# A change to a kernel

A Trainium2 kernel in Tile for eight cores. Each change is traced through the code before it is run; then its result is given, and at the end why.

## The inputs

From the reference program:

~~~python
kernel_name = 'mk_xattn_ffn_d1_seqx_r4_1bff6b'
~~~

The reference program's inputs, by name, type and shape, before any split over the cores:

~~~text
x: bfloat16 [4, 512, 512]
ctx_2048: bfloat16 [4, 512, 512]
L0_xattn_Wq: bfloat16 [512, 512]
L0_xattn_Wk: bfloat16 [512, 512]
L0_xattn_Wv: bfloat16 [512, 512]
L0_ffn_Wr: bfloat16 [512, 7]
L0_ffn_br: bfloat16 [7]
L0_ffn_gate_bias: bfloat16 [7]
L0_ffn_Wup: bfloat16 [7, 512, 512]
L0_ffn_bup: bfloat16 [7, 512]
L0_ffn_Wgate: bfloat16 [7, 512, 512]
L0_ffn_bgate: bfloat16 [7, 512]
L0_ffn_Wdown: bfloat16 [7, 512, 512]
L0_ffn_bdown: bfloat16 [7, 512]
L0_ffn_Wsu: bfloat16 [512, 512]
L0_ffn_bsu: bfloat16 [512]
L0_ffn_Wsg: bfloat16 [512, 512]
L0_ffn_bsg: bfloat16 [512]
L0_ffn_Wsd: bfloat16 [512, 512]
L0_ffn_bsd: bfloat16 [512]
~~~

## The kernel

This version passes the check below.

~~~python
import contextlib
import ml_dtypes
import numpy as np
import concourse.bass as bass
import concourse.tile as tile
from concourse import mybir
from concourse.libnrt import PhysicalAddress, get_dma_mask_from_physical, logical_to_physical_core_id
BF = mybir.dt.bfloat16
F32 = mybir.dt.float32
AF = mybir.ActivationFunctionType
OP = mybir.AluOpType
AX = mybir.AxisListType
P = 128
NT = 2
NE = 7
IF_E = 2
FLAG_AT = 128.5
def input_shard_spec():
    return {
        "x": (("core_a", "core_b"), "hbm", None),
        "ctx_2048": (("core_a", "core_b"), None, None),
    }
def kernel(tc, ins, outs):
    nc = tc.nc
    out = outs[0]
    x_in = ins["x"][0]
    ctx_in = ins["ctx_2048"][0]
    ar = np.arange(P)
    c1 = np.zeros((P, 140), np.float32)
    c1[:, 0:P] = np.eye(P)
    c1[ar, P + ar // 16] = 1.0
    c1[ar, 136 + ar // 16 % 4] = 1.0
    c1_d = nc.inline_tensor(c1)
    c2 = np.zeros((P, 384), np.float32)
    c2[:, 0:128] = ar[:, None] < ar[None, :]
    c2[:, 128:256] = 1.0
    c2[:, 256:384] = ar[None, :]
    c2_d = nc.inline_tensor(c2.astype(ml_dtypes.bfloat16))
    es = contextlib.ExitStack()
    with es:
        es.enter_context(tc.manual_schedule())
        cpool = es.enter_context(tc.sbuf_pool(name="const", bufs=1))
        wpool = es.enter_context(tc.sbuf_pool(name="w", bufs=1))
        work = es.enter_context(tc.sbuf_pool(name="work", bufs=2))
        psM = es.enter_context(tc.psum_pool(name="psM", bufs=2))
        psP = es.enter_context(tc.psum_pool(name="psP", bufs=1))
        ea = es.enter_context(contextlib.ExitStack())
        apool = ea.enter_context(tc.sbuf_pool(name="attn", bufs=1))
        awork = ea.enter_context(tc.sbuf_pool(name="awork", bufs=2))
        psS_cm = tc.psum_pool(name="psS", bufs=1)
        psS = psS_cm.__enter__()
        def C(shape, dt, name):
            return cpool.tile(shape, dt, name=name)
        xt = C([P, NT, 512], BF, "xt")
        nc.sync.dma_start(out=xt[:], in_=x_in.rearrange("(t p) d -> p t d", p=P))
        cst = C([P, 140], F32, "cst")
        nc.scalar.dma_start(out=cst[:], in_=c1_d[:, :])
        Wq, Wk, Wv = ins["L0_xattn_Wq"], ins["L0_xattn_Wk"], ins["L0_xattn_Wv"]
        ctxT = apool.tile([P, 4, 512], BF, name="ctxT")
        wkK = [apool.tile([P, 4, P], BF, name=f"wkK{i}") for i in range(4)]
        wV = [apool.tile([P, 4, 256], BF, name=f"wV{i}") for i in range(2)]
        wq = [apool.tile([P, 4, P], BF, name="wq0"), apool.tile([P, 4, 384], BF, name="wq1")]
        nc.sync.dma_start_transpose(out=ctxT[:], in_=ctx_in)
        nc.sync.dma_start_transpose(out=wkK[0][:], in_=Wk[0:256:2, :])
        nc.sync.dma_start_transpose(out=wq[0][:], in_=Wq[0:P, :])
        nc.sync.dma_start_transpose(out=wkK[1][:], in_=Wk[256:512:2, :])
        nc.sync.dma_start_transpose(out=wV[0][:], in_=Wk[1:512:2, :])
        nc.sync.dma_start_transpose(out=wq[1][:], in_=Wq[P:512, :])
        nc.sync.dma_start_transpose(out=wkK[2][:], in_=Wv[0:256:2, :])
        nc.sync.dma_start_transpose(out=wkK[3][:], in_=Wv[256:512:2, :])
        nc.sync.dma_start_transpose(out=wV[1][:], in_=Wv[1:512:2, :])
        nc.scalar.preload_act_table_set("natural_log_exp_and_others")
        wu, wg, wd = [], [], []
        for e in range(8):
            for lst, nm, snm in ((wu, "L0_ffn_Wup", "L0_ffn_Wsu"), (wg, "L0_ffn_Wgate", "L0_ffn_Wsg"), (wd, "L0_ffn_Wdown", "L0_ffn_Wsd")):
                t = wpool.tile([P, 4, 512], BF, name=f"{nm}{e}")
                src = ins[snm][:, :] if e == 0 else ins[nm][e - 1]
                nc.sync.dma_start(out=t[:], in_=src.rearrange("(t p) i -> p t i", p=P))
                lst.append(t)
        zer = C([P, 512], BF, "zer")
        selw = C([P, 168], BF, "selw")
        beps = C([P, 2], F32, "beps")
        Vp = apool.tile([P, 4, 32, 17], BF, name="Vp")
        nc.vector.memset(zer[:], 0.0)
        nc.vector.memset(selw[:], 0.0)
        nc.vector.memset(beps[:, 0:1], 1e-6)
        nc.vector.memset(beps[:, 1:2], 1e-5)
        nc.gpsimd.memset(Vp[:, :, :, 16:17], 1.0)
        def mtile(shape, dt, name):
            return psM.tile(shape, dt, name=name, tag="M")
        def warm(n, t=None):
            t = t if t is not None else mtile([P, 512], F32, "warm")
            while n > 0:
                c = min(n, 512)
                nc.tensor.matmul(t[:, 0:c], zer[:, 0:P], zer[:, 0:c], start=True, stop=True)
                n -= c
        Sb = [psS.tile([P, 2, 2, 256], F32, name=f"S{i}") for i in range(2)]
        pvb = [psP.tile([P, 512], F32, name=f"pv{i}") for i in range(2)]
        def bank(b):
            return Sb[b // 2][:, b % 2, :, :].rearrange("p a b -> p (a b)")
        warm(10 * 512, pvb[1])
        ident = C([P, P], BF, "ident")
        selT = C([48, 6, P], BF, "selT")
        def build_selT():
            nc.vector.tensor_copy(selT[:].rearrange("p c (g i) -> p (c g) i", i=16), cst[0:48, 0:48].unsqueeze(2).to_broadcast([48, 48, 16]))
        st = work.tile([P, NT, 6], F32, name="lnst")
        mv = work.tile([P, NT, 2], F32, name="lnmv")
        for t in range(NT):
            nc.vector.bn_stats(st[:, t, :], xt[:, t, :])
        for t in range(NT):
            nc.vector.bn_aggr(mv[:, t, :], st[:, t, :])
        rs1 = work.tile([P, NT], F32, name="rs1")
        nc.scalar.activation(rs1[:], mv[:, :, 1], AF.Ln, bias=beps[:, 1:2])
        nc.scalar.activation(rs1[:], rs1[:], AF.Exp, scale=-0.5)
        nc.vector.tensor_copy(ident[:], cst[:, 0:P])
        wr = C([P, 4, NE], BF, "wr")
        nc.gpsimd.dma_start(out=wr[:], in_=ins["L0_ffn_Wr"].rearrange("(t p) e -> p t e", p=P))
        brow = C([16, 512], BF, "brow")
        nc.gpsimd.dma_start(out=brow[0:1, :], in_=ins["L0_ffn_bsu"][None, :])
        nc.gpsimd.dma_start(out=brow[1:8, :], in_=ins["L0_ffn_bup"][:, :])
        nc.gpsimd.dma_start(out=brow[8:9, :], in_=ins["L0_ffn_bsg"][None, :])
        nc.gpsimd.dma_start(out=brow[9:16, :], in_=ins["L0_ffn_bgate"][:, :])
        bd = C([8, 512], BF, "bd")
        nc.gpsimd.dma_start(out=bd[0:7, :], in_=ins["L0_ffn_bdown"][:, :])
        nc.gpsimd.dma_start(out=bd[7:8, :], in_=ins["L0_ffn_bsd"][None, :])
        gb = C([P, 2, NE], BF, "gb")
        nc.gpsimd.dma_start(out=gb[:, 0, :], in_=ins["L0_ffn_br"][None, :].to_broadcast([P, NE]))
        nc.gpsimd.dma_start(out=gb[:, 1, :], in_=ins["L0_ffn_gate_bias"][None, :].to_broadcast([P, NE]))
        cst2 = C([P, 384], BF, "cst2")
        nc.gpsimd.dma_start(out=cst2[:], in_=c2_d[:, :])
        xnT = apool.tile([P, 4, 256], BF, name="xnT")
        xn = [awork.tile([P, 512], BF, name="xn", tag="xn") for _ in range(NT)]
        for t in range(NT):
            nc.vector.tensor_scalar(xn[t][:], xt[:, t, :], mv[:, t, 0:1], rs1[:, t:t + 1], op0=OP.subtract, op1=OP.mult)
        def xn_tr(t, eng):
            pt = mtile([P, 4, P], BF, "pt")
            for k in range(4):
                nc.tensor.transpose(pt[:, k, :], xn[t][:, k * P:(k + 1) * P], ident[:])
            eng(xnT[:, :, t * P:(t + 1) * P], pt[:])
        KT = [apool.tile([P, 512], BF, name=f"KT{j}") for j in range(4)]
        Qm = {}
        kr, qr, sk, sq, pks, psss, rsbs, prs = {}, {}, {}, {}, {}, {}, {}, {}
        def k_mm(j, k, dst=None):
            if k == 0:
                pks[j] = dst if dst is not None else mtile([P, 512], F32, "pk")[:]
            nc.tensor.matmul(pks[j], wkK[j][:, k, :], ctxT[:, k, :], start=(k == 0), stop=(k == 3))
        def k_ev(j, eng=None):
            kr[j] = awork.tile([P, 512], BF, name="kr", tag="kr", bufs=3)
            sk[j] = awork.tile([P, 512], BF, name="sk", tag="sk", bufs=2)
            (eng or nc.vector.tensor_copy)(kr[j][:], pks[j])
            (nc.gpsimd if j else nc.vector).tensor_tensor(sk[j][:], kr[j][:], kr[j][:], op=OP.mult)
        def q_mm(j, k, dst=None):
            if k == 0:
                pks[("q", j)] = dst if dst is not None else mtile([P, 256], F32, "pq")[:]
            lw = wq[0][:, k, :] if j == 0 else wq[1][:, k, (j - 1) * P:j * P]
            nc.tensor.matmul(pks[("q", j)], lw, xnT[:, k, :], start=(k == 0), stop=(k == 3))
        def q_ev(j, act=False):
            pq = pks[("q", j)]
            qr[j] = awork.tile([P, 256], BF, name="qr", tag="qr", bufs=3)
            sq[j] = awork.tile([P, 256], BF, name="sq", tag="sq", bufs=2)
            if act:
                nc.scalar.activation(sq[j][:], pq, AF.Square)
                nc.scalar.copy(qr[j][:], pq)
            else:
                nc.vector.tensor_copy(qr[j][:], pq)
                nc.vector.tensor_tensor(sq[j][:], qr[j][:], qr[j][:], op=OP.mult)
        def ssq_mm(j, c, dst=None):
            if c == 0:
                psss[j] = dst if dst is not None else mtile([P, P], F32, "pss")[:]
            src = sk[j][:, c * P:(c + 1) * P] if c < 4 else sq[j][:, (c - 4) * P:(c - 3) * P]
            nc.tensor.matmul(psss[j], selw[:, 40 - 8 * c:168 - 8 * c], src, start=(c == 0), stop=(c == 5))
        def rsq(j):
            rsbs[j] = awork.tile([48, P], BF, name="rsb", tag="rsb")
            rs = awork.tile([48, P], F32, name="rs", tag="rs", bufs=1)
            nc.scalar.activation(rs[:], psss[j][0:48, :], AF.Ln, bias=beps[0:48, 0:1])
            nc.scalar.activation(rsbs[j][:], rs[:], AF.Exp, scale=-0.5)
        def bcast(j, dst, c):
            nc.tensor.matmul(dst, selT[0:48, c, :], rsbs[j][:], start=True, stop=True)
        def scale_mm(j):
            b = prs[("b", j)] = mtile([P, 512], F32, "pra")
            for c in range(4):
                bcast(j, b[:, c * P:(c + 1) * P], c)
        def scale_mm2(j, dst=None):
            a = prs[j] = dst if dst is not None else mtile([P, 256], F32, "prb")[:]
            for c in (4, 5):
                bcast(j, a[:, (c - 4) * P:(c - 3) * P], c)
        def kt_ev(j, c0=0, c1_=512):
            nc.vector.tensor_tensor(KT[j][:, c0:c1_], kr[j][:, c0:c1_], prs[("b", j)][:, c0:c1_], op=OP.mult)
        def qm_ev(j, Ts, act=False):
            T0, T1 = Ts[0], Ts[-1] + 1
            if T0 == 0:
                Qm[j] = apool.tile([P, NT, 4, P], BF, name="Qm", tag="Qm", bufs=2)
            nc.vector.tensor_tensor(qr[j][:, T0 * P:T1 * P], qr[j][:, T0 * P:T1 * P], prs[j][:, T0 * P:T1 * P], op=OP.mult)
            for m in range(4):
                if act and m >= 2:
                    nc.scalar.activation(Qm[j][:, T0, m, :], qr[j][:, T0 * P:T1 * P], AF.Copy, scale=cst[:, 136 + m:137 + m])
                    continue
                nc.vector.tensor_scalar(Qm[j][:, T0:T1, m, :], qr[j][:, T0 * P:T1 * P].rearrange("p (t q) -> p t q", q=P), cst[:, 136 + m:137 + m], None, op0=OP.mult)
        pvhs = {}
        def v_mm(half, mt, k, dst=None):
            if k == 0:
                pvhs[(half, mt)] = dst if dst is not None else mtile([P, 256], F32, "pvh")
            nc.tensor.matmul(pvhs[(half, mt)][:, 0:256], ctxT[:, k, mt * P:(mt + 1) * P], wV[half][:, k, :], start=(k == 0), stop=(k == 3))
        def v_ev(half, mt, eng=None):
            (eng or nc.vector.tensor_copy)(Vp[:, mt, half * 16:half * 16 + 16, 0:16], pvhs[(half, mt)][:, 0:256].rearrange("p (h d) -> p h d", d=16))
        def u_k(j):
            return [(512, lambda k=k: k_mm(j, k)) for k in range(4)] + [(0, lambda: k_ev(j))]
        def u_q(j):
            return [(256, lambda k=k: q_mm(j, k)) for k in range(4)] + [(0, lambda: q_ev(j))]
        def u_v(half, mt):
            return [(256, lambda k=k: v_mm(half, mt, k)) for k in range(4)] + [(0, lambda: v_ev(half, mt))]
        def u_ssq(j):
            return [(128, lambda c=c: ssq_mm(j, c)) for c in range(6)] + [(0, lambda: deferred.append(lambda: rsq(j)))]
        def u_scale(j):
            return [(512, lambda: scale_mm(j)), (0, lambda: kt_ev(j)), (256, lambda: scale_mm2(j)), (0, lambda: qm_ev(j, (0, 1)))]
        x2 = C([P, NT, 512], F32, "x2")
        xh = [C([P, 512], BF, f"xh{t}") for t in range(NT)]
        x2T = [C([P, 4, P], BF, f"x2T{t}") for t in range(NT)]
        order = [(T, j) for j in range(4) for T in range(NT)]
        steps = [(T, j, mt) for (T, j) in order for mt in range(4)]
        pps, pvt = {}, {}
        def emit_S(i):
            T, j, mt = steps[i]
            for g in range(2):
                nc.tensor.matmul(Sb[i % 2][:, g, :, :].rearrange("p a b -> p (a b)"), KT[j][64 * g:64 * g + 64, mt * P:(mt + 1) * P],
                                 Qm[j][64 * g:64 * g + 64, T, :, :], start=True, stop=True)
        def emit_exp(i):
            pps[i] = awork.tile([P, 2, 4, P], BF, name="pp", tag="pp", bufs=3)
            nc.scalar.activation(pps[i][:].rearrange("p a b q -> p (a b q)"), Sb[i % 2][:].rearrange("p a b q -> p (a b q)"), AF.Exp, scale=0.25)
        def emit_PV(i):
            T, j, mt = steps[i]
            if (T, j // 2) not in pvt:
                pvt[(T, j // 2)] = pvb[T]
                nc.tensor.matmul(pvt[(T, j // 2)][:], zer[:, 0:P], zer[:], start=True, stop=False, skip_group_check=True)
            pv = pvt[(T, j // 2)]
            for g in range(2):
                for m in range(4):
                    h = 8 * j + 4 * g + m
                    nc.tensor.matmul(pv[:, (h % 16) * 17:(h % 16) * 17 + 17], pps[i][:, g, m, :], Vp[:, mt, h, :], start=False, stop=False, skip_group_check=True)
        st2 = [C([P, 4, 6], F32, f"st2_{t}") for t in range(NT)]
        xhl = [apool.tile([P, 2, 512], BF, name=f"xhl{t}") for t in range(NT)]
        nst = [0, 0]
        rza = C([P, NT, 32], F32, "rza")
        def post(T, c0, w, hi_eng=None):
            nh, h0 = w // 16, c0 // 16 % 16
            hs = slice(c0, c0 + w)
            pvv = pvb[T][:, h0 * 17:(h0 + nh) * 17].rearrange("p (h c) -> p h c", c=17)
            rz = rza[:, T, c0 // 16:c0 // 16 + nh]
            ns = nst[T]
            nst[T] += 1
            x2s, hi = x2[:, T, hs], xhl[T][:, 0, hs]
            return [
                lambda: nc.vector.reciprocal(rz, pvv[:, :, 16]),
                lambda: nc.vector.tensor_tensor(x2s.rearrange("p (h d) -> p h d", d=16), pvv[:, :, 0:16], rz.unsqueeze(2).to_broadcast([P, nh, 16]), op=OP.mult),
                lambda: nc.vector.tensor_tensor(x2s, x2s, xt[:, T, hs], op=OP.add),
                lambda: (hi_eng or nc.vector.tensor_copy)(hi, x2s),
                lambda: nc.vector.bn_stats(st2[T][:, ns, :], x2s),
                lambda: nc.vector.tensor_tensor(xhl[T][:, 1, hs], x2s, hi, op=OP.subtract),
            ]
        gx = {}
        def gate_tr(T, ks, eng):
            pt = mtile([P, 4, P], BF, "ptg")
            n_ = 2 * len(ks)
            for i, k in enumerate(ks):
                for hl in range(2):
                    nc.tensor.transpose(pt[:, 2 * i + hl, :], xhl[T][:, hl, k * P:(k + 1) * P], ident[:])
            g = work.tile([P, n_, P], BF, name="gx", tag=f"gx{n_}", bufs=4 if n_ == 2 else 2)
            for i, k in enumerate(ks):
                gx[(T, k)] = g[:, 2 * i:2 * i + 2, :]
            eng(g[:, 0:n_, :], pt[:, 0:n_, :])
        mv2, rs2, nmr, pgs, tgb = {}, {}, {}, {}, {}
        def ln2_stat(T):
            mv2[T] = work.tile([P, 2], F32, name="mv2", tag="mv2")
            nc.vector.bn_aggr(mv2[T][:], st2[T][:, 0:nst[T], :].rearrange("p a b -> p (a b)"))
        def ln2_rstd(T):
            rs2[T] = work.tile([P, 1], F32, name="rs2", tag="rs2")
            nc.scalar.activation(rs2[T][:], mv2[T][:, 1:2], AF.Ln, bias=beps[:, 1:2])
            nc.scalar.activation(rs2[T][:], rs2[T][:], AF.Exp, scale=-0.5)
        def ln2_nmr(T, eng=None):
            nmr[T] = work.tile([P, 1], F32, name="nmr", tag="nmr")
            (eng or nc.vector).tensor_scalar(nmr[T][:], mv2[T][:, 0:1], rs2[T][:], -1.0, op0=OP.mult, op1=OP.mult)
        def ln2_apply(T):
            nc.scalar.activation(xh[T][:], x2[:, T, :], AF.Identity, scale=rs2[T][:], bias=nmr[T][:])
        def ln2_apply_v(T):
            nc.vector.tensor_scalar(xh[T][:], x2[:, T, :], mv2[T][:, 0:1], rs2[T][:], op0=OP.subtract, op1=OP.mult)
        def ln2_tr(T, eng):
            pt = mtile([P, 4, P], BF, "pt2")
            for k in range(4):
                nc.tensor.transpose(pt[:, k, :], xh[T][:, k * P:(k + 1) * P], ident[:])
            eng(x2T[T][:], pt[:])
        csum, gbs = C([P, NE], F32, "csum"), C([P, NE], F32, "gbs")
        def gate_off(T, i, eng):
            if i == 0:
                tgb[T] = work.tile([P, 2, NE], F32, name="tgb", tag="tgb")
            if eng is nc.gpsimd:
                eng.tensor_scalar(tgb[T][:, i, :], csum[:], nmr[T][:], None, op0=OP.mult)
                eng.tensor_tensor(tgb[T][:, i, :], tgb[T][:, i, :], (gbs, gb[:, 0])[i][:], op=OP.add)
                return
            eng.scalar_tensor_tensor(tgb[T][:, i, :], csum[:], nmr[T][:], (gbs, gb[:, 0])[i][:], op0=OP.mult, op1=OP.add)
        def gate_mm(T, ks=(0, 1, 2, 3)):
            if 0 in ks:
                pgs[T] = mtile([P, 8], F32, "pg")
            for k in ks:
                for hl in range(2):
                    nc.tensor.matmul(pgs[T][:, 0:NE], gx[(T, k)][:, hl, :], wr[:, k, :], start=(k == 0 and hl == 0), stop=(k == 3 and hl == 1))
        mk, gmt, pen2, prob, gbt, m8t, posm, gt = {}, {}, {}, {}, {}, {}, {}, {}
        def top2_steps(T):
            gbi = gbt[T] = work.tile([P, 8], F32, name="gbi", tag="gbi")
            nc.gpsimd.memset(gbi[:, 7:8], -3.0e38)
            m8 = m8t[T] = work.tile([P, 8], F32, name="m8", tag="m8")
            mk[T] = C([P, NE], BF, f"mk{T}")
            pen2[T] = C([P, NE], F32, f"pen2_{T}")
            g = gt[T] = work.tile([P, 8], F32, name="g", tag="g")
            return [
                lambda: nc.vector.scalar_tensor_tensor(gbi[:, 0:NE], pgs[T][:, 0:NE], rs2[T][:], tgb[T][:, 0, :], op0=OP.mult, op1=OP.add),
                lambda: nc.vector.max(m8[:], gbi[:]),
                lambda: nc.vector.tensor_scalar(mk[T][:], gbi[:, 0:NE], m8[:, 1:2], None, op0=OP.is_ge),
                lambda: nc.vector.tensor_scalar(pen2[T][:], gbi[:, 0:NE], m8[:, 1:2], 1000.0, op0=OP.is_lt, op1=OP.mult),
                lambda: nc.vector.scalar_tensor_tensor(g[:, 0:NE], pgs[T][:, 0:NE], rs2[T][:], tgb[T][:, 1, :], op0=OP.mult, op1=OP.add),
            ]
        def top2(T):
            for f in top2_steps(T):
                f()
        def top2b(T):
            pen = work.tile([P, 8], F32, name="pen", tag="pen")
            nc.vector.tensor_scalar(pen[:, 0:NE], gbt[T][:, 0:NE], m8t[T][:, 1:2], -1.0e30, op0=OP.is_lt, op1=OP.mult)
            gm = gmt[T] = work.tile([P, 8], F32, name="gm", tag="gm")
            nc.vector.tensor_tensor(gm[:, 0:NE], gt[T][:, 0:NE], pen[:, 0:NE], op=OP.add)
            nmx = work.tile([P, 1], F32, name="nmx", tag="nmx")
            nc.vector.tensor_reduce(nmx[:], gm[:, 0:NE], axis=AX.X, op=OP.max, negate=True)
            ex = gt[(T, "ex")] = work.tile([P, 8], F32, name="ex", tag="ex")
            se = gt[(T, "se")] = work.tile([P, 1], F32, name="se", tag="se")
            nc.scalar.activation(ex[:, 0:NE], gm[:, 0:NE], AF.Exp, bias=nmx[:], accum_out=se[:])
        def probs(T):
            rse = work.tile([P, 1], F32, name="rse", tag="rse")
            nc.vector.reciprocal(rse[:], gt[(T, "se")][:])
            prob[T] = C([P, 8], F32, f"prob{T}")
            nc.gpsimd.memset(prob[T][:, 7:8], 1.0)
            nc.vector.tensor_scalar(prob[T][:, 0:NE], gt[(T, "ex")][:, 0:NE], rse[:], None, op0=OP.mult)
        OH = [C([P, NE, P], BF, f"OH{t}") for t in range(NT)]
        LT, ones, iot = cst2[:, 0:128], cst2[:, 128:256], cst2[:, 256:384]
        bT = C([P, 4, 16], F32, "bT")
        ppos = {}
        def positions_mm(T):
            pp_ = ppos[T] = mtile([P, 8], F32, "ppos")
            if T == 1:
                nc.tensor.matmul(pp_[:, 0:NE], ones, mk[0][:], start=True, stop=False)
            nc.tensor.matmul(pp_[:, 0:NE], LT, mk[T][:], start=(T == 0), stop=True)
        def positions_ev(T):
            posm[T] = C([P, NE], F32, f"posm{T}")
            nc.vector.tensor_tensor(posm[T][:], ppos[T][:, 0:NE], pen2[T][:], op=OP.add)
        def onehot(T, e, eng=None):
            (eng or nc.vector).tensor_scalar(OH[T][:, e - 1, :], iot, posm[T][:, e - 1:e], None, op0=OP.is_equal)
        def misc_consts():
            nc.vector.tensor_tensor(gbs[:], gb[:, 0, :], gb[:, 1, :], op=OP.add)
            pcs = mtile([P, 8], F32, "pcs")
            for k in range(4):
                nc.tensor.matmul(pcs[:, 0:NE], ones, wr[:, k, :], start=(k == 0), stop=(k == 3))
            nc.vector.tensor_copy(csum[:], pcs[:, 0:NE])
            ptb = mtile([P, 4, 16], BF, "ptb")
            for k in range(4):
                nc.tensor.transpose(ptb[:, k, :], brow[:, k * P:(k + 1) * P], ident[0:16, 0:16])
            nc.vector.tensor_copy(bT[:], ptb[:])
        pus, phs, uTs, hbs, gTs, ths, aas = {}, {}, {}, {}, {}, {}, {}
        def up_mm(e, key, rhs, alloc, its=(0, 1, 2, 3)):
            if 0 in its:
                pus[key] = alloc("pu")
            for it in its:
                for k in range(4):
                    nc.tensor.matmul(pus[key][:, it * P:(it + 1) * P], wu[e][:, k, it * P:(it + 1) * P], rhs[:, k, :], start=(k == 0), stop=(k == 3))
        def up_ev(e, key):
            uTs[key] = u = work.tile([P, 4, P], BF, name="uT", tag="uT", bufs=3)
            nc.vector.tensor_tensor(u[:], pus[key].rearrange("p (a b) -> p a b", b=P), bT[:, :, e:e + 1].to_broadcast([P, 4, P]), op=OP.add)
        def up_act(e, key):
            uTs[key] = u = work.tile([P, 4, P], BF, name="uT", tag="uT", bufs=3)
            for it in range(4):
                nc.scalar.activation(u[:, it, :], pus[key][:, it * P:(it + 1) * P], AF.Identity, bias=bT[:, it, e:e + 1])
        def gate_half(e, key, ih, alloc):
            u = uTs[key]
            phs[(key, ih)] = ph = alloc("ph")
            for i2 in range(2):
                it = 2 * ih + i2
                for k in range(4):
                    nc.tensor.matmul(ph[:, i2 * P:(i2 + 1) * P], wg[e][:, k, it * P:(it + 1) * P], u[:, k, :], start=(k == 0), stop=(k == 3))
        def gate_ev(e, key, ih):
            if ih == 0:
                hbs[key] = work.tile([P, 4, P], BF, name="hb", tag="hb", bufs=3)
            sl = slice(2 * ih, 2 * ih + 2)
            nc.vector.tensor_tensor(hbs[key][:, sl, :], phs[(key, ih)][:, 0:256].rearrange("p (a b) -> p a b", b=P),
                                    bT[:, sl, 8 + e:9 + e].to_broadcast([P, 2, P]), op=OP.add)
        def act_th(key, ih):
            if ih == 0:
                ths[key] = work.tile([P, 4, P], BF, name="th", tag="th")
            sl = slice(2 * ih, 2 * ih + 2)
            nc.scalar.activation(ths[key][:, sl, :], hbs[key][:, sl, :], AF.Tanh, scale=0.5)
        def act_a(key):
            aas[key] = work.tile([P, 4, P], BF, name="aa", tag="aa")
            nc.vector.tensor_tensor(aas[key][:], hbs[key][:], uTs[key][:], op=OP.mult)
        def act_g(key, ih):
            th = ths[key]
            if ih == 0:
                gTs[key] = C([P, 4, P], BF, f"gT{key}")
            sl = slice(2 * ih, 2 * ih + 2)
            nc.vector.tensor_scalar(th[:, sl, :], th[:, sl, :], 0.5, 0.5, op0=OP.mult, op1=OP.add)
            nc.vector.tensor_tensor(gTs[key][:, sl, :], aas[key][:, sl, :], th[:, sl, :], op=OP.mult)
        xss = {}
        def gather(e):
            pgx = mtile([P, 4, P], F32, "pgx")
            for k in range(4):
                for T in range(NT):
                    nc.tensor.matmul(pgx[:, k, :], xh[T][:, k * P:(k + 1) * P], OH[T][:, e - 1, :], start=(T == 0), stop=(T == 1))
            xss[e] = work.tile([P, 4, P], BF, name="xs", tag="xs")
            nc.scalar.copy(xss[e][:], pgx[:])
        def m_alloc(name):
            return mtile([P, 512], F32, name)[:]
        def guard():
            ok = work.tile([P, 64], F32, name="ok", tag="ok", bufs=1)
            bad = work.tile([P, 64], BF, name="bad", tag="bad", bufs=1)
            rzf = rza[:].rearrange("p t h -> p (t h)")
            nc.gpsimd.tensor_scalar(ok[:], rzf, 1.0e-9, None, op0=OP.is_ge)
            nc.gpsimd.tensor_scalar(bad[:], rzf, 1.0e6, None, op0=OP.is_le)
            nc.gpsimd.tensor_tensor(ok[:], ok[:], bad[:], op=OP.mult)
            nc.gpsimd.tensor_scalar(bad[:], ok[:], 0.5, 1000.0, op0=OP.is_lt, op1=OP.mult)
            return bad
        def guard_mm(bad):
            pf = pvb[1][0:1, :]
            nc.tensor.matmul(pf[:, 0:NE], ones[:, 0:1], mk[0][:], start=True, stop=False)
            nc.tensor.matmul(pf[:, 0:NE], ones[:, 0:1], mk[1][:], start=False, stop=True)
            nc.tensor.matmul(pf[:, NE:NE + 64], ones[:, 0:1], bad[:], start=True, stop=True)
            return pf
        def guard_flag(pf):
            mx = work.tile([1, 1], F32, name="fmx", tag="fmx", bufs=1)
            nc.vector.tensor_reduce(mx[:], pf[:, 0:NE + 64], axis=AX.X, op=OP.max)
            flag = C([1, 1], mybir.dt.int32, "flag")
            nc.vector.tensor_scalar(flag[:], mx[:], FLAG_AT, None, op0=OP.is_gt)
            return flag
        def slow_arm(neutral):
            for t_ in neutral:
                nc.gpsimd.memset(t_, 0.0)
            with tc.sbuf_pool(name="slow", bufs=1) as sp, tc.tile_pool(name="slowd", bufs=1, space=bass.MemoryType.DRAM) as dp:
                npt = [0]
                def ptile(shape, dt, nm):
                    npt[0] += 1
                    t = pvb[npt[0] % 2][0:shape[0], :]
                    t = (t.bitcast(BF) if dt == BF else t)[:, 0:int(np.prod(shape[1:]))]
                    return t if len(shape) == 2 else t.rearrange("p (a b) -> p a b", b=shape[2])
                def T_(shape, dt, nm):
                    return sp.tile(shape, dt, name=nm, tag=nm)
                def tr(dst, src, n_=4):
                    pt = ptile([P, 4, P], BF, "spt")
                    for k in range(n_):
                        nc.tensor.transpose(pt[:, k, :], src(k), ident[:])
                    nc.scalar.copy(dst, pt[:, 0:n_, :])
                def rstd(v, eps, scale=1.0):
                    nc.scalar.activation(v, v, AF.Ln, bias=eps, scale=scale)
                    nc.scalar.activation(v, v, AF.Exp, scale=-0.5)
                def layernorm(dst, src):
                    a, m = T_([P, 6], F32, "la"), T_([P, 2], F32, "lm")
                    nc.vector.bn_stats(a[:], src)
                    nc.vector.bn_aggr(m[:], a[:])
                    rstd(m[:, 1:2], beps[:, 1:2])
                    nc.vector.tensor_scalar(dst, src, m[:, 0:1], m[:, 1:2], op0=OP.subtract, op1=OP.mult)
                def proj(lhs, rhs):
                    ps = ptile([P, 512], F32, "sproj")
                    for k in range(4):
                        nc.tensor.matmul(ps[:], lhs(k), rhs(k), start=(k == 0), stop=(k == 3))
                    return ps[:]
                rd = dp.tile([18 * P, 512], BF, name="rd")
                ws = dp.tile([3, 8, 512, 512], BF, name="ws")
                nc.sync.dma_start(out=rd[0:512, :], in_=ctx_in)
                nc.sync.dma_start(out=rd[1280:1792, :], in_=Wq[:, :])
                for o, r0 in ((0, 768), (1, 1792)):
                    for a, w_ in enumerate((Wk, Wv)):
                        nc.sync.dma_start(out=rd[r0 + a * 256:r0 + a * 256 + 256, :], in_=w_[o:512:2, :])
                for k, (nm_, snm) in enumerate((("L0_ffn_Wup", "L0_ffn_Wsu"), ("L0_ffn_Wgate", "L0_ffn_Wsg"), ("L0_ffn_Wdown", "L0_ffn_Wsd"))):
                    nc.sync.dma_start(out=ws[k, 0], in_=ins[snm][:, :])
                    nc.sync.dma_start(out=ws[k, 1:8], in_=ins[nm_][:, :, :])
                xb = T_([P, 512], BF, "xb")
                for T in range(NT):
                    layernorm(xb[:], xt[:, T, :])
                    nc.sync.dma_start(out=rd[512 + T * P:640 + T * P, :], in_=xb[:])
                dT = T_([P, 4, 18 * P], BF, "dT")
                KQ = T_([P, 4, 768], BF, "KQ")
                KQf = KQ[:].rearrange("p j c -> p (j c)")
                V = T_([P, 6, 512], BF, "V")
                x2f = x2[:].rearrange("p t d -> p (t d)")
                xtf = xt[:].rearrange("p t d -> p (t d)")
                f, q, r = T_([P, 512], F32, "sf"), T_([P, 512], F32, "sq_"), T_([P, 32], F32, "sr")
                with tc.For_i(0, 18, 1, hint_engines=()) as i:
                    nat = T_([P, 512], BF, "xb")
                    nc.sync.dma_start(out=nat[:], in_=rd[bass.ds(i * P, P), :])
                    tr(dT[:, :, bass.ds(i * P, P)], lambda k: nat[:, k * P:(k + 1) * P])
                with tc.For_i(0, 6, 1, hint_engines=()) as i:
                    act = T_([P, 4, P], BF, "act")
                    nc.vector.tensor_copy(act[:], dT[:, :, bass.ds(i * P, P)])
                    wsel = T_([P, 4, 512], BF, "wsel")
                    nc.vector.tensor_copy(wsel[:], dT[:, :, bass.ds((i // 4) * 512 + 768, 512)])
                    kn = T_([P, 512], BF, "xb")
                    nc.scalar.copy(f[:], proj(lambda k: act[:, k, :], lambda k: wsel[:, k, :]))
                    nc.vector.tensor_tensor(q[:], f[:], f[:], op=OP.mult)
                    nc.vector.tensor_reduce(r[:], q[:].rearrange("p (h d) -> p h d", d=16), axis=AX.X, op=OP.add)
                    rstd(r[:], beps[:, 0:1], 1.0 / 16)
                    nc.vector.tensor_tensor(kn[:].rearrange("p (h d) -> p h d", d=16), f[:].rearrange("p (h d) -> p h d", d=16),
                                            r[:].unsqueeze(2).to_broadcast([P, 32, 16]), op=OP.mult)
                    tr(KQ[:, :, bass.ds(i * P, P)], lambda k: kn[:, k * P:(k + 1) * P])
                    nc.scalar.copy(V[:, bass.ds(i, 1), :], proj(lambda k: act[:, k, :], lambda k: dT[:, k, 1792:2304]).unsqueeze(1))
                with tc.For_i(0, 64, 1, hint_engines=()) as i:
                    kj = T_([P, 512], BF, "kj")
                    nc.scalar.copy(kj[:], KQf[:, bass.ds((i % 32) // 8 * 768, 512)])
                    vh = T_([P, 4, 16], BF, "vh")
                    nc.scalar.copy(vh[:], V[:, 0:4, bass.ds(i % 32 * 16, 16)])
                    qm = T_([P, P], BF, "qm")
                    nc.vector.tensor_scalar(qm[:], KQf[:, bass.ds((i % 32) // 8 * 768 + (i // 32) * P + 512, P)], cst[:, bass.ds(i % 8 + P, 1)], None, op0=OP.mult)
                    ps = ptile([P, 512], F32, "ss")
                    nc.tensor.matmul(ps[:], qm[:], kj[:], start=True, stop=True)
                    nm = T_([P, 2], F32, "nm")
                    nc.vector.tensor_reduce(nm[:, 0:1], ps[:], axis=AX.X, op=OP.max, negate=True)
                    nc.scalar.mul(nm[:, 0:1], nm[:, 0:1], 0.25)
                    p_ = T_([P, 512], BF, "xb")
                    nc.scalar.activation(p_[:], ps[:], AF.Exp, scale=0.25, bias=nm[:, 0:1], accum_out=nm[:, 1:2])
                    pT = T_([P, 4, P], BF, "act")
                    tr(pT[:], lambda k: p_[:, k * P:(k + 1) * P])
                    po = ptile([P, 16], F32, "spo")
                    for mt in range(4):
                        nc.tensor.matmul(po[:], pT[:, mt, :], vh[:, mt, :], start=(mt == 0), stop=(mt == 3))
                    nc.vector.reciprocal(nm[:, 1:2], nm[:, 1:2])
                    nc.vector.scalar_tensor_tensor(x2f[:, bass.ds(i * 16, 16)], po[:], nm[:, 1:2], xtf[:, bass.ds(i * 16, 16)], op0=OP.mult, op1=OP.add)
                with tc.For_i(0, NT, 1, hint_engines=()) as T:
                    res = T_([P, 512], F32, "sq_")
                    nc.vector.tensor_copy(res[:], x2f[:, bass.ds(T * 512, 512)])
                    hT = [T_([P, 4, P], BF, f"hT{i}") for i in range(2)]
                    hb = T_([P, 512], BF, "xb")
                    layernorm(f[:], res[:])
                    nc.vector.tensor_copy(hb[:], f[:])
                    tr(hT[0][:], lambda k: hb[:, k * P:(k + 1) * P])
                    nc.vector.tensor_tensor(f[:], f[:], hb[:], op=OP.subtract)
                    hl = T_([P, 512], BF, "xb2")
                    nc.scalar.copy(hl[:], f[:])
                    tr(hT[1][:], lambda k: hl[:, k * P:(k + 1) * P])
                    pg = ptile([P, 8], F32, "spg")
                    for i in range(2):
                        for k in range(4):
                            nc.tensor.matmul(pg[:, 0:NE], hT[i][:, k, :], wr[:, k, :], start=(i == 0 and k == 0), stop=(i == 1 and k == 3))
                    lg, bi, m8 = (T_([P, 8], F32, nm_) for nm_ in ("s_lg", "s_bi", "s_m8"))
                    pr, z = T_([P, 9], F32, "s_pr"), T_([P, 2], F32, "nm")
                    nc.gpsimd.memset(bi[:], -3.0e38)
                    nc.gpsimd.memset(pr[:], 1.0)
                    nc.vector.tensor_tensor(lg[:, 0:NE], pg[:, 0:NE], gb[:, 0, :], op=OP.add)
                    nc.vector.tensor_tensor(bi[:, 0:NE], lg[:, 0:NE], gb[:, 1, :], op=OP.add)
                    nc.vector.max(m8[:], bi[:])
                    nc.vector.tensor_scalar(bi[:, 0:NE], bi[:, 0:NE], m8[:, 1:2], -1.0e30, op0=OP.is_lt, op1=OP.mult)
                    nc.vector.tensor_tensor(lg[:, 0:NE], lg[:, 0:NE], bi[:, 0:NE], op=OP.add)
                    nc.vector.tensor_reduce(z[:, 0:1], lg[:, 0:NE], axis=AX.X, op=OP.max, negate=True)
                    nc.scalar.activation(pr[:, 1:8], lg[:, 0:NE], AF.Exp, bias=z[:, 0:1], accum_out=z[:, 1:2])
                    nc.vector.reciprocal(z[:, 1:2], z[:, 1:2])
                    nc.vector.tensor_scalar(pr[:, 1:8], pr[:, 1:8], z[:, 1:2], None, op0=OP.mult)
                    pb = T_([P, 8], BF, "s_pb")
                    nc.scalar.copy(pb[:], pr[:, 1:9])
                    ppt = ptile([8, P], BF, "s_ppt")
                    nc.tensor.transpose(ppt[:], pb[:], ident[:])
                    pbT = T_([8, P], BF, "s_pbT")
                    nc.scalar.copy(pbT[:], ppt[:])
                    po = ptile([P, 512], F32, "s_po")
                    nc.tensor.matmul(po[:], pbT[:], bd[:], start=True, stop=True)
                    nc.vector.tensor_tensor(res[:], res[:], po[:], op=OP.add)
                    with tc.For_i(0, 8, 1, hint_engines=()) as e:
                        w_ = dT[:].rearrange("p k c -> p (k c)")[:, 0:12 * 512].rearrange("p (a c) -> p a c", c=512)
                        for k in range(3):
                            nc.sync.dma_start(out=w_[:, 4 * k:4 * k + 4, :], in_=ws[k, bass.ds(e, 1)].rearrange("o (t p) i -> p (o t) i", p=P))
                        bb = T_([P, 4, 2], F32, "bb")
                        nc.gpsimd.tensor_copy(bb[:, :, 0:1], bT[:, :, bass.ds(e, 1)])
                        nc.gpsimd.tensor_copy(bb[:, :, 1:2], bT[:, :, bass.ds(e + 8, 1)])
                        pe = T_([P, 1], F32, "pe")
                        nc.gpsimd.tensor_copy(pe[:], pr[:, bass.ds(e, 1)])
                        u, h2, th = (T_([P, 4, P], BF, nm_) for nm_ in ("s_u", "s_hb", "s_th"))
                        def dense(dst, src, k0, b):
                            t1 = T_([P, 512], BF, "xb")
                            nc.scalar.copy(t1[:], proj(lambda k: src[:, k, :], lambda k: w_[:, k0 + k, :]))
                            pt = ptile([P, 4, P], BF, "spt")
                            for k in range(4):
                                nc.tensor.transpose(pt[:, k, :], t1[:, k * P:(k + 1) * P], ident[:])
                            nc.vector.tensor_tensor(dst[:], pt[:], bb[:, :, b:b + 1].to_broadcast([P, 4, P]), op=OP.add)
                        dense(u, hT[0], 0, 0)
                        dense(h2, u, 4, 1)
                        nc.scalar.activation(th[:], h2[:], AF.Tanh, scale=0.5)
                        nc.vector.tensor_scalar(th[:], th[:], 0.5, 0.5, op0=OP.mult, op1=OP.add)
                        nc.vector.tensor_tensor(h2[:], h2[:], u[:], op=OP.mult)
                        nc.vector.tensor_tensor(h2[:], h2[:], th[:], op=OP.mult)
                        nc.vector.scalar_tensor_tensor(res[:], proj(lambda k: h2[:, k, :], lambda k: w_[:, 8 + k, :]), pe[:], res[:], op0=OP.mult, op1=OP.add)
                    nc.vector.tensor_copy(x2f[:, bass.ds(T * 512, 512)], res[:])
        xn_tr(0, nc.scalar.copy)
        nc.vector.tensor_scalar(selw[:, 40:48], cst[:, P:P + 8], 1.0 / 16, None, op0=OP.mult)
        build_selT()
        xn_tr(1, nc.vector.tensor_copy)
        for k in range(4):
            k_mm(0, k, bank(0))
        k_ev(0)
        for k in range(4):
            q_mm(0, k, bank(1)[:, 0:256])
        q_ev(0, act=True)
        warm(512, pvb[1])
        for c in range(6):
            ssq_mm(0, c, bank(2)[:, 0:P])
        rsq(0)
        for k in range(4):
            k_mm(1, k)
        scale_mm2(0, bank(3)[:, 0:256])
        scale_mm(0)
        qm_ev(0, (0,), act=True)
        kt_ev(0, 0, 128)
        kt_ev(0, 128, 512)
        for k in range(4):
            v_mm(0, 0, k, pvb[1])
        qm_ev(0, (1,))
        k_ev(1, nc.scalar.copy)
        v_ev(0, 0)
        emit_S(0)
        for k in range(4):
            v_mm(0, 1, k, pvb[0])
        v_ev(0, 1)
        def tr_item(T, ks):
            return [(256 * len(ks), lambda: gate_tr(T, ks, nc.vector.tensor_copy))]
        cur = [0]
        def wpv(n_):
            while n_ > 0:
                c = min(n_, 240)
                nc.tensor.matmul(pvb[cur[0]][:, 272:272 + c], zer[:, 0:P], zer[:, 0:c], start=False, stop=False, skip_group_check=True)
                n_ -= c
        def W(n_):
            return [(n_, lambda: wpv(n_))]
        queue = u_v(0, 2) + u_q(1) + u_v(0, 3) + u_ssq(1) + u_q(2) + u_scale(1) + u_k(2)
        queue += u_v(1, 0) + u_v(1, 1) + u_ssq(2) + u_v(1, 2) + u_scale(2) + u_k(3) + u_q(3) + u_v(1, 3) + u_ssq(3)
        queue += tr_item(0, (0, 1)) + W(256) + u_scale(3) + tr_item(1, (0, 1))
        posts = {12: (0, 0, 256), 16: (1, 0, 256), 20: (0, 256, 128), 24: (1, 256, 128)}
        p0 = post(0, 384, 128)
        late = {
            24: [lambda: gate_tr(0, (2,), nc.vector.tensor_copy), lambda: wpv(256)],
            25: [lambda: wpv(256), misc_consts],
            26: [lambda: wpv(480)],
            27: [lambda: gate_tr(1, (2,), nc.vector.tensor_copy), lambda: wpv(256)],
            28: [lambda: wpv(480)] + [p0[i] for i in (0, 1, 2, 4)] + [lambda: ln2_stat(0), p0[3], p0[5]],
            29: [lambda: wpv(480)],
            30: [lambda: ln2_rstd(0), lambda: wpv(240), lambda: gate_tr(0, (3,), nc.vector.tensor_copy), lambda: ln2_nmr(0, nc.gpsimd),
                 lambda: gate_off(0, 0, nc.gpsimd), lambda: gate_off(0, 1, nc.gpsimd), lambda: ln2_apply_v(0)],
            31: [lambda: gate_mm(0), lambda: wpv(480)],
        }
        n = len(steps)
        deferred = []
        bg = []
        done = 0
        for i in range(n):
            emit_exp(i)
            while deferred:
                deferred.pop(0)()
            if i + 1 < n:
                emit_S(i + 1)
            if i >= 1:
                emit_PV(i - 1)
            cur[0] = steps[max(i - 1, 0)][0]
            if i in late:
                assert not queue
                for f in late[i]:
                    f()
            else:
                target = 1024 * (i + 1) if i < 6 else 6144 + 870 * (i - 5)
                cur[0] = steps[max(i - 1, 0)][0]
                while queue and (done < target - 100 or queue[0][0] == 0):
                    c, f = queue.pop(0)
                    f()
                    done += c
                if done < target - 200:
                    wpv(480)
                    done = target
            if i in posts:
                bg.extend(post(*posts[i]))
            for _ in range(2):
                if bg:
                    bg.pop(0)()
        emit_PV(n - 1)
        psS_cm.__exit__(None, None, None)
        psE = es.enter_context(tc.psum_pool(name="psE", bufs=1))
        banks = [psE.tile([P, 512], F32, name=f"bk{i}") for i in range(4)]
        p1 = post(1, 384, 128, nc.scalar.copy)
        t0 = top2_steps(0)
        p1[0]()
        ln2_tr(0, nc.scalar.copy)
        t0[0]()
        p1[1]()
        t0[1]()
        p1[2]()
        p1[3]()
        t0[2]()
        p1[4]()
        t0[3]()
        ln2_stat(1)
        t0[4]()
        ln2_rstd(1)
        p1[5]()
        warm(768, banks[3])
        up_mm(0, "s0", x2T[0], lambda name: banks[0][:], (0, 1, 2))
        positions_mm(0)
        gate_tr(1, (3,), nc.scalar.copy)
        up_mm(0, "s0", x2T[0], None, (3,))
        positions_ev(0)
        ln2_apply_v(1)
        ln2_nmr(1)
        gate_off(1, 0, nc.vector)
        gate_off(1, 1, nc.vector)
        up_act(0, "s0")
        gate_mm(1)
        ln2_tr(1, nc.scalar.copy)
        nc.scalar.preload_act_table_set("exp_and_others")
        gate_half(0, "s0", 0, lambda name: banks[1][:])
        top2(1)
        positions_mm(1)
        positions_ev(1)
        gate_half(0, "s0", 1, lambda name: banks[2][:])
        onehot(0, 1, nc.gpsimd)
        onehot(1, 1)
        onehot(0, 2, nc.gpsimd)
        gather(1)
        gate_ev(0, "s0", 0)
        act_th("s0", 0)
        gate_ev(0, "s0", 1)
        act_th("s0", 1)
        onehot(1, 2)
        act_a("s0")
        for t in range(NT):
            onehot(t, 3, nc.gpsimd)
        ea.close()
        pieces = [(0, 0), (1, 0), (0, 256), (1, 256)]
        accs = [pvb[0][:, 0:256], pvb[1][:, 0:256], banks[1][:, 0:256], banks[2][:, 0:256]]
        def acc_mm(piece, lhsT, rhs, start=False):
            nc.tensor.matmul(accs[piece], lhsT, rhs, start=start, stop=False, skip_group_check=True)
        def down_shared(piece):
            T, c0 = pieces[piece]
            for k in range(4):
                acc_mm(piece, gTs[f"s{T}"][:, k, :], wd[0][:, k, c0:c0 + 256], start=(k == 0))
        pTb = {}
        pbs = {}
        def bias_pb(T):
            pbs[T] = work.tile([P, 8], BF, name="pb", tag="pb")
            nc.gpsimd.tensor_copy(pbs[T][:], prob[T][:])
        def bias_prep(T):
            pb = pbs[T]
            ppt = mtile([8, P], BF, "ppt")
            nc.tensor.transpose(ppt[:], pb[:], ident[:])
            pTb[T] = C([8, P], BF, f"pTb{T}")
            nc.scalar.copy(pTb[T][:], ppt[:])
        def bias_out(piece):
            T, c0 = pieces[piece]
            acc_mm(piece, pTb[T][:], bd[:, c0:c0 + 256])
        OHw, pTe, ys = {}, {}, {}
        def comb_w(e):
            for T in range(NT):
                OHw[(T, e)] = w = work.tile([P, P], BF, name="ohw", tag="ohw", bufs=6)
                nc.gpsimd.tensor_scalar(w[:], iot, posm[T][:, e - 1:e], prob[T][:, e - 1:e], op0=OP.is_equal, op1=OP.mult)
        def comb_t(e):
            pt = mtile([P, 2, P], BF, "ptc")
            for T in range(NT):
                nc.tensor.transpose(pt[:, T, :], OHw[(T, e)][:], ident[:])
            pTe[e] = C([P, 2, P], BF, f"pTe{e}")
            nc.scalar.copy(pTe[e][:], pt[:])
        ypool = es.enter_context(tc.sbuf_pool(name="ypool", bufs=1))
        def down(e, half):
            py = banks[0] if e % 2 else banks[3]
            if e not in ys:
                ys[e] = ypool.tile([P, 512], BF, name=f"y{e}")
            cs = slice(256 * half, 256 * half + 256)
            for k in range(4):
                nc.tensor.matmul(py[:, 0:256], gTs[e][:, k, :], wd[e][:, k, cs], start=(k == 0), stop=(k == 3))
            (nc.vector.tensor_copy if e % 2 and (half or e > 1) else nc.scalar.copy)(ys[e][:, cs], py[:, 0:256])
        def combine(e, piece):
            T, c0 = pieces[piece]
            acc_mm(piece, pTe[e][:, T, :], ys[e][:, c0:c0 + 256])
        def U(e):
            return lambda name: (banks[0] if e % 2 else banks[3])[:]
        H = (lambda name: banks[1][:], lambda name: banks[2][:])
        badt = guard()
        up_mm(0, "s1", x2T[1], U(0))
        up_act(0, "s1")
        act_g("s0", 0)
        act_g("s0", 1)
        up_mm(1, 1, xss[1], U(1))
        gather(2)
        top2b(0)
        pflag = guard_mm(badt)
        up_ev(1, 1)
        top2b(1)
        flag_t = guard_flag(pflag)
        for ih in range(2):
            gate_half(0, "s1", ih, H[ih])
            gate_ev(0, "s1", ih)
            act_th("s1", ih)
        probs(0)
        act_a("s1")
        act_g("s1", 0)
        act_g("s1", 1)
        probs(1)
        for e in range(1, 8):
            if e == IF_E:
                flag = nc.values_load(flag_t[0:1, 0:1], min_val=0, max_val=1)
                with tc.If(flag > 0, preferred_fallthrough_block=False):
                    slow_arm([xh[0][:], xh[1][:], prob[0][:], prob[1][:], uTs[e][:], xss[e + 1][:]] + [g_[:] for g_ in gTs.values()])
                for t in range(NT):
                    onehot(t, 4, nc.gpsimd)
            if e < 7:
                up_mm(e + 1, e + 1, xss[e + 1], U(e + 1))
                up_ev(e + 1, e + 1)
            if e < 6:
                gather(e + 2)
            if 2 <= e < 5:
                for t in range(NT):
                    onehot(t, e + 3, nc.gpsimd)
            if e >= 2:
                comb_w(e - 1)
            if e == 7:
                down_shared(0)
                bias_out(0)
            for ih in range(2):
                gate_half(e, e, ih, H[ih])
                gate_ev(e, e, ih)
                act_th(e, ih)
            if e > 2:
                comb_t(e - 2)
            act_a(e)
            act_g(e, 0)
            act_g(e, 1)
            if e == 3:
                bias_pb(0)
                bias_pb(1)
            if e in (5, 6):
                bias_prep(e - 5)
        opool = es.enter_context(tc.sbuf_pool(name="opool", bufs=1))
        ob = [opool.tile([P, 256], BF, name=f"ob{i}") for i in range(4)]
        every = [opool.tile([P, 7, 256], BF, name=f"every{i}") for i in range(4)]
        def finish_piece(i):
            T, c0 = pieces[i]
            nc.vector.tensor_tensor(ob[i][:], accs[i], x2[:, T, c0:c0 + 256], op=OP.add)
        comb_w(7)
        for half in range(2):
            p0_, p1_ = 2 * half, 2 * half + 1
            for i in (p0_, p1_):
                if i:
                    down_shared(i)
                    bias_out(i)
            for e in range(1, 8):
                down(e, half)
                if half == 0 and e in (1, 3):
                    comb_t((6, 7)[e // 2])
                if e > 2:
                    combine(e - 2, p0_)
                    if half == 0:
                        combine(e - 2, p1_)
            if half == 0:
                for i in (p0_, p1_):
                    combine(6, i)
                for i in (p0_, p1_):
                    combine(7, i)
                    finish_piece(i)
            else:
                combine(6, p0_)
                for e in (1, 2):
                    combine(e, p1_)
                combine(7, p0_)
                finish_piece(p0_)
                for e in range(3, 8):
                    combine(e, p1_)
                finish_piece(p1_)
        out_v = out.rearrange("b (r t p) d -> p (b r) t d", r=2, t=2, p=P)
        with tc.collective(replica_groups=[list(range(8))], shared_outs=[t[:] for t in every], sems=len(pieces)) as cc:
            for arm in tc.SwitchCoreId([mybir.EngineType.Pool, mybir.EngineType.SP, mybir.EngineType.Activation], n=256):
                rank = arm.logical % 8
                base = arm.logical - rank
                node = arm.node_id_4
                if rank == 0:
                    cc.wait_entry_barrier(synchronizes=[t[:] for t in every])
                    inc = 0
                    for r in range(1, 8):
                        src = logical_to_physical_core_id(base + r, node, trn_type="TRN2")
                        inc += bin(get_dma_mask_from_physical(src, arm.pa.phys)).count("1")
                    for i, (T, c0) in enumerate(pieces):
                        nc.scalar.dma_start(out=out_v[:, 0, T, c0:c0 + 256], in_=ob[i][:])
                        cc.wait_inc(cc.sems[i], inc, acquire=[every[i][:]])
                        nc.sync.dma_start(out=out_v[:, 1:8, T, c0:c0 + 256], in_=every[i][:])
                else:
                    dst = logical_to_physical_core_id(base, node, trn_type="TRN2")
                    pa = PhysicalAddress.from_phys(dst, node_id=node)
                    for i in range(len(pieces)):
                        cc.remote_dma(every[i][:, rank - 1, :], ob[i][:], remote_sem=cc.sems[i],
                                      pid=pa.pnc, routing_id=pa.rid, dma_engine_mask=get_dma_mask_from_physical(arm.pa.phys, dst))
~~~

## The check

Each version is built for the chip and then run in the instruction-level simulator with its race detector on. The run must end, and the outputs must be finite and agree with the reference within bounds. A version can fail by a data race, a semaphore race, a deadlock, NaN or inf, wrong values, a read of memory that it has not written, or a refusal by the build. The simulator fills memory that was never written with NaN and refuses most reads of bytes that still belong to an earlier tile. Tile gives a tile its slot at its first write; tiles of one tag take their slots in the order in which the code first writes them, while other ready work may be reordered; a deadlock over slots is found when the kernel is built.

## Change 1, to the kernel above

~~~diff
--- before.py
+++ after.py
@@ -222,8 +222,10 @@
         def emit_S(i):
             T, j, mt = steps[i]
             for g in range(2):
-                nc.tensor.matmul(Sb[i % 2][:, g, :, :].rearrange("p a b -> p (a b)"), KT[j][64 * g:64 * g + 64, mt * P:(mt + 1) * P],
-                                 Qm[j][64 * g:64 * g + 64, T, :, :], start=True, stop=True)
+                for a in range(2):
+                    r0 = 64 * g + 32 * a
+                    nc.tensor.matmul(Sb[i % 2][:, g, a, :], KT[j][r0:r0 + 32, mt * P:(mt + 1) * P],
+                                     Qm[j][r0:r0 + 32, T, 2 * a:2 * a + 2, :], start=True, stop=True, tile_position=(r0, 0))
         def emit_exp(i):
             pps[i] = awork.tile([P, 2, 4, P], BF, name="pp", tag="pp", bufs=3)
             nc.scalar.activation(pps[i][:].rearrange("p a b q -> p (a b q)"), Sb[i % 2][:].rearrange("p a b q -> p (a b q)"), AF.Exp, scale=0.25)
~~~

### Trace

1. The diff has one hunk, in `emit_S`. Each `g` used to issue one matmul with 64 contraction rows and 512 output columns. It now issues two, `a` = 0 and 1, each with 32 rows from `r0 = 64 * g + 32 * a`, moving operand `Qm[j][r0:r0 + 32, T, 2 * a:2 * a + 2, :]`, output `Sb[i % 2][:, g, a, :]`, and `tile_position=(r0, 0)`. Buffers touched: `KT`, `Qm` and the PSUM tiles `S0`, `S1`. No tag, pool or semaphore line changes.

2. Are the products the same? `c1[ar, 136 + ar // 16 % 4] = 1.0` gives the mask, and `qm_ev` multiplies `qr` by column `136 + m` into `Qm[:, T, m, :]`. Slice m is therefore nonzero only on partitions with p // 16 % 4 = m. For g=0, m=0 that is rows 0-15, and for m=1 rows 16-31; both lie in r0=0. m=2 and m=3 lie in rows 32-63, r0=32. For g=1 the rows are 64-95 and 96-127. The rows dropped from each product multiplied zeros, so the values would agree.

3. Do shapes and output places agree? The stationary operand is [32, 128], the moving operand [32, 2, 128] with 256 columns, and the output [128, 256]. Column block `g, a` of `Sb` holds m = 2a and 2a+1, the order in which `emit_exp` flattens `p a b q` into `pps[i]`, where `emit_PV` reads `[:, g, m, :]`. Closed.

4. Are the operands legal? Row starts are 0, 32, 64 and 96. The Trainium skill's TensorE page allows tile positions at multiples of 32 that match the operands' start partitions, and the output starts at partition 0, so column tile 0 matches. The operands are bf16 in SBUF and the output is fp32 in PSUM. 256 columns fit a bank. Closed.

5. Are the bytes written before they are read? For step 0, `qm_ev(0, (0,), act=True)` fills all four m of T=0, and `kt_ev(0, 0, 128)` fills the mt=0 columns, both before `emit_S(0)`. The 32-row slices lie inside the 64-row slices read before. Closed.

6. Does `start=True` on a=1 damage a=0? It clears the written-bits of the whole bank, not the data. Neither half is accumulated into later: each is a single matmul with `stop=True`. The values survive this part.

7. Which banks are written, and from which row tiles? `Sb[i]` is [P, 2, 2, 256] fp32, 4096 bytes per partition, two banks. Index g picks the bank, and a picks bytes 0-1023 or 1024-2047 inside it. Trip i=0: g=0, a=0 writes bank 0 of `S0` from rows 0-31; g=0, a=1 writes the same bank from rows 32-63; g=1 writes bank 1 from rows 64-95 and then from rows 96-127. A middle trip, i=15, does the same in `S1`, as does the last, i=31.

8. Is anything ordering the a=0 and a=1 writes? They are consecutive on TensorE: the inner loop issues one after the other with no wait between. Both cover all 128 output partitions, hence all quadrants of the bank. The Trainium skill's page on TensorE says matmuls on distinct row groups run concurrently, starts about 4 ns apart, while 256 columns need over 100 ns even warm. Matmuls complete in program order, but that does not keep them from overlapping in time.

9. Does disjointness of columns save it? The Trainium skill's PSUM page says different row tiles may not access one bank at the same time, that software must synchronise them, and that two such writes into one bank and quadrant raised a collision at four or more fp32 columns. Here there are 256 columns. Dependencies drawn between two TensorE instructions give queue order only, which is not enough across row tiles. The old code avoided this: its row tiles at 0 and 64 went to g=0 and g=1, two different banks. The suspicion stands.

10. Remaining places: `emit_exp(i)` reads both banks after all four writers, by tracked dependencies; `emit_S(i + 1)` goes to the other `Sb` tile; `emit_PV` writes `pvb`, in other banks. a=1 of g=0 and a=0 of g=1 are in different banks. No slot changes, so no deadlock over slots arises.

11. Forecast: arithmetic, shapes and initialisation hold. The one fault is in the first `emit_S(0)`: row tiles (0, 0) and (32, 0) write the same bank of `S0` with nothing holding them apart, repeated for both g in all 32 steps. A PSUM bank conflict reported as a race is expected first. The residual doubt is whether the detector models overlap between row tiles.

Verdict before the run: it fails with a data race (chance of passing: 14 in 100).

### Result

The version failed with a data race.

~~~text
concourse.bass_interp.WorkerRaceCondition: Worker process crashed during simulation: 1 (exit code 1), 2 (exit code 1), 3 (exit code 1), 4 (exit code 1), 5 (exit code 1), 6 (exit code 1), 7 (exit code 1), 8 (exit code 1)
Worker 1 raised bass_rust.PsumBankConflict: PSUM bank conflict (core 0): PE WRITE(S0_202) and the earlier PE WRITE(S0_202) both use PSUM bank 4, partitions 0-31, and nothing orders them: the earlier instruction is PE instruction #96 and engine PE is only synchronized with PE instructions through #86. PSUM collision: two Tensor Engine matmuls from different row tiles (stationary operands at SBUF partitions 0 and 32, tiling mode 32x128) write the same PSUM bank quadrant (partitions 0-127 and 0-127) without ordering. The PE array runs different row tiles of one tiling mode concurrently; on trn2 t [cut]
Prior Instruction I-342 :  PE Matmult out=[dt.float32@S0_202_set:[[1024, 128], [1, 256]]] in=[dt.bfloat16@Qm_320_set:[[1024, 32], [1, 256]], dt.bfloat16@KT0_248_set:[[512, 32], [1, 128]]] start_tensor_calc=True stop_tensor_calc=True tile_size=(32, 128) tile_position=(0, 0) ldweights=False  layer=timed_kernel
Current Instruction I-343 :  PE Matmult wait:S[Activation_88]>=9 out=[dt.float32@S0_202_set+256:[[1024, 128], [1, 256]]] in=[dt.bfloat16@Qm_320_set+33024:[[1024, 32], [1, 256]], dt.bfloat16@KT0_248_set+16384:[[512, 32], [1, 128]]] start_tensor_calc=True stop_tensor_calc=True tile_size=(32, 128) tile_position=(32, 0) ldweights=False  layer=timed_kernel
Prior Instruction Traceback:
File "kernel.py", line 619, in kernel
emit_S(0)
File "kernel.py", line 227, in emit_S
nc.tensor.matmul(Sb[i % 2][:, g, a, :], KT[j][r0:r0 + 32, mt * P:(mt + 1) * P],
~~~

## Trying a fix

Steps 7 to 9 found it. I-342 and I-343 are `a` = 0 and 1 of `g` = 0: row tiles 0 and 32, both in `S0_202`, bank 4. Four row tiles need four banks, which `S0` and `S1` together supply.

~~~diff
--- before.py
+++ after.py
@@ -225,9 +225,10 @@
                 for a in range(2):
                     r0 = 64 * g + 32 * a
-                    nc.tensor.matmul(Sb[i % 2][:, g, a, :], KT[j][r0:r0 + 32, mt * P:(mt + 1) * P],
+                    nc.tensor.matmul(Sb[g][:, a, 0, :], KT[j][r0:r0 + 32, mt * P:(mt + 1) * P],
                                      Qm[j][r0:r0 + 32, T, 2 * a:2 * a + 2, :], start=True, stop=True, tile_position=(r0, 0))
         def emit_exp(i):
             pps[i] = awork.tile([P, 2, 4, P], BF, name="pp", tag="pp", bufs=3)
-            nc.scalar.activation(pps[i][:].rearrange("p a b q -> p (a b q)"), Sb[i % 2][:].rearrange("p a b q -> p (a b q)"), AF.Exp, scale=0.25)
+            for g in range(2):
+                nc.scalar.activation(pps[i][:, g, :, :].rearrange("p (a b) q -> p a (b q)", b=2), Sb[g][:, :, 0, :], AF.Exp, scale=0.25)
         def emit_PV(i):
             T, j, mt = steps[i]
~~~

Each row tile now owns one of four banks in every step. `emit_exp(i)` precedes `emit_S(i + 1)` in the code, so the overlapping rewrite waits for both reads. PSUM stays at eight banks. The early users of `bank(0)` to `bank(3)` are read before `emit_S(0)`, and their columns overlap the scores, so those reads are tracked too. The split activation keeps m in order. The remaining risk is another row-tile rule in the detector, or an access-pattern refusal. Chance of passing: 88 in 100.

The patched version passed the check.

The run confirms that the patched version passes; it was not run on a chip. The patch cures the fault and keeps the four 32-row tiles, each with its own bank. It gives up the alternation of `S0` and `S1`: `emit_S(i + 1)` now waits for both reads of `emit_exp(i)`. "Four row tiles need four banks" holds only where no wait orders their writes; waits between writes to one bank would be another cure.

## Why change 1 failed

The rule comes from the message and from the Trainium skill's PSUM page: different row tiles may not access one bank at the same time, and software must order them. Queue order on TensorE does not. Before the change, the row tiles at 0 and 64 wrote different banks, picked by `g`.

A chip would likely be harmed (not run): the PSUM page measured error 1004 for such pairs at four or more fp32 columns, and each write here has 256.

The trace in hindsight. The forecast was right. Steps 7 to 9 decided it. The result settles the closing doubt, whether the detector models row tiles running together; it does, and it stops at `emit_S(0)`. One phrase is proved false: step 8 says there is "no wait between" the pair, but the second matmul carries a wait on an Activation semaphore. That wait does not order it after the first, so step 8's conclusion that the two writes may overlap stands. The failing run did not reach a comparison of values, which steps 2 to 6 argue. The patched version keeps the same 32-row products and passes, which agrees with those steps. No second fault showed.

To carry over. When matmuls of one tiling mode run in different row tiles, for instance after one is split along its contraction rows, check that those of different row tiles write different PSUM banks or quadrants, or have a wait or an explicit drain between them that orders one write after the other; disjoint columns of one bank and quadrant and TensorE queue order do not protect them.
